# A change to a kernel

A Trainium2 kernel in raw Bass. Each change is traced through the code before it is run; then its result is given, and at the end why.

## The kernel

This version passes the check below. Parts that the changes do not touch are left out, as marked.

~~~python
from contextlib import ExitStack
import numpy as np
import concourse.bass as bass
from concourse import mybir
dt = mybir.dt
F32, F16, BF16, F8 = dt.float32, dt.float16, dt.bfloat16, dt.float8e4
I32, U16, U8 = dt.int32, dt.uint16, dt.uint8
ALU = mybir.AluOpType
ACT = mybir.ActivationFunctionType
AX = mybir.AxisListType
P = 128
BANK = 512
# ... lines 13 to 18 left out
EPS = 1e-5
FIXED = 4096.0
LT = 4
GATE_SCALE = 32.0
class Tally:
    def __init__(self, handle):
        self.handle, self.n = handle, 0
    def up(self):
        self.n += 1
        return 1
def build_program(nc, x, src, dst, et, g_w, g_ih, g_hh, g_bih, g_bhh, c_w0, c_b0, c_w1, c_b1,
                  r_w, r_self, m_win, m_bin, m_rw, m_rb, m_ww, m_wb, m_w1, m_b1, m_w2, m_b2,
                  m_cw, m_cb, m_wout, m_bout, out):
    N, D = x.shape
    E = src.shape[0]
    NT = -(-N // P)
    NP = NT * P
# ... lines 36 to 40 left out
    NC = NU * UW * WN
# ... lines 42 to 50 left out
    NCH = -(-NP // BANK)
    CUT = [P * (NT * k // NCH + (NT * k % NCH > 0)) for k in range(NCH + 1)]
    CH = [(a, min(b, N) - a) for a, b in zip(CUT, CUT[1:])]
# ... lines 54 to 62 left out
    NLAY, H = m_rw.shape[0], m_win.shape[1]
# ... lines 64 to 69 left out
    vec, act, pool, pe, sp = nc.vector, nc.scalar, nc.gpsimd, nc.tensor, nc.sync
    top = ExitStack()
    made = []
    def sem(name, ctx=top):
        return ctx.enter_context(nc.semaphore(name))
    def sbuf(ctx, name, shape, dtype):
        made.append(name)
        return ctx.enter_context(nc.sbuf_tensor(f"{name}_{len(made)}", shape, dtype))
# ... lines 78 to 81 left out
    def tiles_of(ch):
        return [(ch[0] // P + k, k) for k in range(-(-ch[1] // P))]
    def chunk_rows(ch):
        ts = tiles_of(ch)
        return P if len(ts) > 1 else rows_of(ts[0][0]), ts[0][0], len(ts)
    def chunk_of(i):
        return max(k for k in range(NCH) if CUT[k] <= i * P)
    def node_rows(ap):
        return ap[0:FULL, :].rearrange("(i p) f -> p i f", p=P), ap[FULL:N, :]
    steps = Tally(sem("dve_steps"))
    mark = {}
    def settle():
        vec.wait_ge(steps.handle, steps.n)
# ... lines 95 to 100 left out
    dinv_row = nc.dram_tensor("dinv_row", (N,), F32).ap()
# ... lines 102 to 104 left out
    bank = [psum[:, i * BANK:(i + 1) * BANK] for i in range(8)]
    A = sbuf(top, "counts", [P, NT, NC], F8)
# ... lines 107 to 110 left out
    xn = sbuf(top, "x_nodes", [P, NT, D], F32)
    ln_centered, ln_squared, ln_varied, ln_rooted = sem("ln_centered"), sem("ln_squared"), sem("ln_varied"), sem("ln_rooted")
    ln_scaled, ln_high, ln_low, rows_turned, rows_kept = sem("ln_scaled"), sem("ln_high"), sem("ln_low"), sem("rows_turned"), sem("rows_kept")
    ln_stages = {"n": 0, "split": 0, "rows": 0}
    class Norm:
        def __init__(self, ctx, hn, h16=None, residual=False, room=None):
            self.hn, self.h16, self.residual = hn, h16, residual
            if room is None:
                room = sbuf(ctx, "ln_sq", [P, 2 * LT * D], F32)[:]
            self.sq = [room[:, i * LT * D:(i + 1) * LT * D].rearrange("p (i f) -> p i f", f=D) for i in range(2)]
            self.st = sbuf(ctx, "ln_st", [P, 3, NT], F32)
            self.base, self.split = ln_stages["n"], ln_stages["split"]
            ln_stages["n"] += NGR
            ln_stages["split"] += NGR if h16 is not None else 0
# ... lines 125 to 130 left out
        def wide(self, g, k):
            s = GROUPS[g]
            return self.st[:, k, s, None].to_broadcast([P, s.stop - s.start, D])
        def dve(self, among=()):
            hn, st, h16 = self.hn, self.st, self.h16
            for x_ in range(NGR + 3):
# ... lines 137 to 151 left out
                if 0 <= x_ - 2 < NGR:
                    s = GROUPS[x_ - 2]
                    vec.wait_ge(ln_rooted, self.at(x_ - 2))
                    vec.reciprocal(st[:, 2, s], st[:, 2, s]).then_inc(steps.handle, steps.up())
                    settle()
                    vec.scalar_tensor_tensor(hn[:, s, :], hn[:, s, :], 0.0, self.wide(x_ - 2, 2), ALU.max, ALU.mult).then_inc(ln_scaled, 1)
                if 0 <= x_ - 3 < NGR:
                    g = x_ - 3
                    s = GROUPS[g]
                    if h16 is not None:
                        vec.wait_ge(ln_high, self.split_at(g))
                        vec.scalar_tensor_tensor(h16[:, 1, s, :], hn[:, s, :], FIXED, h16[:, 0, s, :], ALU.mult, ALU.subtract).then_inc(ln_low, 1)
                    if self.residual:
                        vec.wait_ge(ln_scaled, self.at(g))
                        vec.tensor_tensor(xn[:, s, :], xn[:, s, :], hn[:, s, :], ALU.add).then_inc(steps.handle, steps.up())
        def act(self, among=()):
            for x_ in range(NGR + 2):
                if x_ in among:
                    among[x_]()
                if x_ < NGR:
                    act.wait_ge(ln_centered, self.at(x_))
                    act.activation(self.square(x_), self.hn[:, GROUPS[x_], :], ACT.Square).then_inc(ln_squared, 1)
                if 0 <= x_ - 1 < NGR:
                    s = GROUPS[x_ - 1]
                    act.wait_ge(ln_varied, self.at(x_ - 1))
                    act.activation(self.st[:, 2, s], self.st[:, 1, s], ACT.Sqrt).then_inc(ln_rooted, 1)
                if 0 <= x_ - 2 < NGR and self.h16 is not None:
                    s = GROUPS[x_ - 2]
                    act.wait_ge(ln_scaled, self.at(x_ - 2))
                    act.activation(self.h16[:, 0, s, :], self.hn[:, s, :], ACT.Copy, scale=FIXED).then_inc(ln_high, 1)
        def pe_split(self, g):
            pe.wait_ge(ln_high, self.split_at(g))
            pe.wait_ge(ln_low, self.split_at(g))
    class Rows:
        def __init__(self, norm, ht):
            self.norm, self.ht, self.base = norm, ht, ln_stages["rows"]
            ln_stages["rows"] += NGR
        def last(self):
            return self.base + NGR
        def pe(self):
            for g, s in enumerate(GROUPS):
                pe.wait_ge(ln_scaled, self.norm.at(g))
                if g >= 2:
                    pe.wait_ge(rows_kept, self.base + g - 1)
                at = 0
                for i in range(s.start, s.stop):
                    r_ = rows_of(i)
                    m = pe.transpose(bank[6 + g % 2][:, at:at + r_], self.norm.hn[0:r_, i, :], ident[0:r_, 0:r_])
                    at += r_
                m.then_inc(rows_turned, 1)
        def act(self):
            for g, s in enumerate(GROUPS):
# ... lines 204 to 209 stand in the diff
        vec.tensor_scalar(work.bitcast(I32), work.bitcast(I32), 0x7F800000, None, ALU.bitwise_and).then_inc(steps.handle, steps.up())
        settle()
        vec.tensor_scalar(sc_.bitcast(I32), work.bitcast(I32), -1.0, float((127 + 14 + 127) << 23), ALU.mult, ALU.add).then_inc(steps.handle, steps.up())
        vec.tensor_scalar(inv_.bitcast(I32), work.bitcast(I32), float(14 << 23), None, ALU.subtract).then_inc(steps.handle, steps.up())
        settle()
    NL = g_w.shape[0]
    held = ExitStack()
    g_hn = sbuf(held, "g_hn", [P, NT, D], F32)
    g_h16 = sbuf(held, "g_h16", [P, 2, NT, D], F16)
    gfold = sbuf(held, "g_fold", [P, NL + 1, 3, D], F32)
# ... lines 220 to 222 left out
    early_room = xn[:].rearrange("p i f -> p (i f)").bitcast(F16)
    g_early = [early_room[:, 2 * BANK * k:2 * BANK * (k + 1)].rearrange("p (x n) -> p x n", x=2) for k in range(EARLY)]
    x_out, x_back = sem("x_out"), sem("x_back")
    AG_SCALE = GATE_SCALE / FIXED / COUNT_SCALE
    g_summed, g_summed_high, g_summed_low = (sem("g_" + n) for n in ("summed", "summed_high", "summed_low"))
# ... lines 228 to 233 left out
    with ExitStack() as c1:
# ... lines 235 to 244 left out
        with ExitStack() as c0:
# ... lines 246 to 262 left out
            norm = Norm(c0, g_hn, g_h16, residual=True)
# ... lines 264 to 521 left out
        for ci in range(EARLY):
# ... lines 523 to 534 left out
        def pe_counts():
# ... lines 536 to 554 left out
            for g in range(NG):
                q = g % 2
                ci, tiles = early_tiles(g)
# ... lines 558 to 631 left out
    deg_in, inv_out = sem("deg_in"), sem("inv_out")
    deg_rooted = sem("deg_rooted")
    class Degrees:
        def __init__(self, ctx):
            self.nd = sbuf(ctx, "nd", [EP, 3, N // EP], F32)
# ... lines 637 to 641 left out
        def act(self):
            act.wait_ge(steps.handle, mark["deg_more"])
            act.activation(self.nd[:, 1, :], self.nd[:, 1, :], ACT.Sqrt).then_inc(deg_rooted, 1)
        def dve(self):
            nd = self.nd
            vec.wait_ge(deg_in, 16)
            vec.tensor_scalar(nd[:, 1, :], nd[:, 0, :], 1.0, None, ALU.add).then_inc(steps.handle, steps.up())
            mark["deg_more"] = steps.n
            vec.tensor_scalar(nd[:, 2, :], nd[:, 0, :], 1.0, None, ALU.max).then_inc(steps.handle, steps.up())
            settle()
            vec.wait_ge(deg_rooted, 1)
            vec.reciprocal(nd[:, 1:3, :], nd[:, 1:3, :]).then_inc(steps.handle, steps.up())
            mark["inverses"] = steps.n
# ... lines 655 to 658 left out
    R = 4
# ... lines 660 to 662 left out
        j, i0, n_ = PIECES[n]
# ... lines 664 to 668 left out
    class Symmetric:
        def __init__(self, ctx):
            self.buf = [sbuf(ctx, f"sym_blocks{i}", [P, 2, SPAN * P], I32) for i in range(R)]
            self.pe_at = self.dve_at = 0
        def sp(self, among=()):
# ... lines 674 to 692 left out
        def pe_step(self, also=None):
# ... lines 694 to 696 left out
            k, bk = n % R, 6 + self.pe_at % 2
# ... lines 698 to 712 left out
        def dve_step(self):
# ... lines 714 to 716 left out
            k, bk = n % R, 6 + self.dve_at % 2
            vec.wait_ge(sym_turned, self.dve_at + 1)
            o = self.buf[k][:, :, b0 * P:(b0 + g) * P].bitcast(U16)
            t = bank[bk].rearrange("p (t x) -> p t x", t=2)[:, :, 0:g * P].bitcast(U16)
# ... lines 721 to 723 left out
        sem("g_" + n) for n in ("first_high", "first_low", "state_high", "state_low"))
    gate_max, gate_high = sem("gate_max"), sem("gate_high")
# ... lines 726 to 737 stand in the diff
            ht16 = g_hn[:].rearrange("p i f -> p (i f)").bitcast(F16)[:, 0:2 * N].rearrange("p (x n) -> p x n", x=2)
            rows = Rows(norm, ht)
            degrees = Degrees(c)
            ag16 = [sbuf(c, f"g_ag16{i}", [P, 2, BANK], F16) for i in range(2)]
# ... lines 742 to 747 stand in the diff
            def sp_gru():
                counts_out()
                degrees.sp()
                sym.sp(among={R + 2: sp_x_back})
# ... lines 752 to 757 left out
            def pe_gru():
                made = {"turned": 0}
                def other(bk):
                    if bk == BT and made["turned"]:
                        pe.wait_ge(g_low, made["turned"])
                def finish(l, ci):
                    pe.wait_ge(g_state, l * NCH + ci + 1)
                    sym.pe_bank_free(BT)
                    other(BT)
                    c_, cw = CH[ci]
                    pe_turn_to_nodes(BT, ht[:, c_:CUT[ci + 1]], CH[ci]).then_inc(g_turned, 1)
                    made["turned"] += 1
                def gate_b(l, ci):
                    n, q = l * NCH + ci, ci % 2
# ... lines 772 to 782 stand in the diff
                    m.then_inc(g_hidden, 1)
                def gate_c(l, ci):
                    n, q, cw = l * NCH + ci, ci % 2, CH[ci][1]
# ... lines 786 to 791 stand in the diff
                        m.then_inc(made_of, 1)
                def sum_tile(l, ci, i):
                    n, bk = l * NCH + ci, ci % 2
                    c_, cw = CH[ci]
                    if i == 0 and sums_before(n, ci) > 0:
                        pe.wait_ge(g_summed_low, sums_before(n, ci))
                    if l > 0 and i == tiles_of(CH[chunk_of(i)])[0][0]:
                        pe.wait_ge(g_low, (l - 1) * NCH + chunk_of(i) + 1)
                        pe.wait_ge(g_high, (l - 1) * NCH + chunk_of(i) + 1)
                    for part in range(2):
                        m = pe.matmul(bank[bk][:, 0:cw], h16[l % 2][:, part, i, :], A[:, i, c_:c_ + cw],
# ... lines 803 to 805 left out
                def sum_chunk(l, ci, gates_of=None):
                    for i in range(NT):
                        if l > 0 and ci == 0 and i == tiles_of(CH[LC - 1])[0][0]:
                            finish(l - 1, LC - 1)
                        if l > 0 and ci == 0 and i == tiles_of(CH[LC])[0][0]:
                            finish(l - 1, LC)
# ... lines 812 to 817 left out
                        for what in AMONG.get(i, ""):
                            if what == "S" and l > 0:
                                sym.pe_step(other)
                            if what == "b" and gates_of is not None:
                                gate_b(l, gates_of)
# ... lines 823 to 828 stand in the diff
                pe.wait_ge(rows_kept, rows.last())
                pe.wait_ge(gate_high, 1)
                pe.wait_ge(steps.handle, mark["gate_low"])
                sum_chunk(0, EARLY + 1, gates_of=0)
                for ci in range(1, NCH):
                    gate_b(0, ci)
                    for i, _ in tiles_of(CH[ci - 2]) if ci >= 2 else ():
                        sum_tile(1, 0, i)
                    sym.pe_step(other)
                    gate_c(0, ci)
                    finish(0, ci - 1)
                    sym.pe_step(other)
                for i, _ in tiles_of(CH[LC - 1]):
                    sum_tile(1, 0, i)
                finish(0, LC)
                for i, _ in tiles_of(CH[LC]):
                    sum_tile(1, 0, i)
                for l in range(1, NL):
# ... lines 847 to 862 stand in the diff
                    act.wait_ge(g_summed, n + 1)
                    if sums_before(n, ci) > 0:
                        act.wait_ge(g_input, sums_before(n, ci))
                    act.activation(ag16[q][:, 0, 0:cw], bank[q][:, 0:cw], ACT.Copy, scale=AG_SCALE).then_inc(g_summed_high, 1)
                def state_high(ci, made):
                    c_, cw = CH[ci]
                    act.activation(ht16[:, 0, c_:c_ + cw], ht[:, c_:c_ + cw], ACT.Copy, scale=GATE_SCALE).then_inc(made, 1)
                def gate_c(l, ci):
                    n, q, cw = l * NCH + ci, ci % 2, CH[ci][1]
                    act.wait_ge(g_reset, n + 1)
                    if before(n, ci) > 0:
                        act.wait_ge(g_state, before(n, ci))
                    act.activation(rr[q][:, 0:cw], bank[BR][:, 0:cw], ACT.Sigmoid, scale=unscale, bias=gb[:, 2, 0:1]).then_inc(g_reset_kept, 1)
                    act.wait_ge(g_update, n + 1)
                    act.activation(zz[q][:, 0:cw], bank[BZ][:, 0:cw], ACT.Sigmoid, scale=unscale, bias=gb[:, 2, 1:2]).then_inc(g_update_kept, 1)
                    act.wait_ge(g_gated_sum, n + 1)
                    act.activation(nn[q][:, 0:cw], tt[q][:, 0:cw], ACT.Tanh, scale=unscale, bias=gb[:, 0, 2:3]).then_inc(g_new, 1)
                def finish(l, ci):
                    if l == NL - 1:
                        return
                    n = l * NCH + ci
                    r_, i0, n_ = chunk_rows(CH[ci])
                    act.wait_ge(g_state, n + 1)
                    state_high(ci, g_state_high)
                    act.wait_ge(g_turned, n + 1)
                    act.activation(h16[(l + 1) % 2][0:r_, 0, i0:i0 + n_, :], bank[BT][0:r_, 0:n_ * P].rearrange("p (i f) -> p i f", f=D),
                                   ACT.Copy, scale=FIXED).then_inc(g_high, 1)
# ... lines 890 to 892 left out
                act.activation(gw16[:, 0], gfold[:], ACT.Copy, scale=gsc[:, 1:2]).then_inc(gate_high, 1)
                degrees.act()
                rows.act()
                gate_a(0, EARLY)
                act.wait_ge(rows_kept, rows.last())
                state_high(0, g_first_high)
                for ci in range(NCH):
                    if ci < LC:
                        state_high(ci + 1, g_first_high)
                    gate_c(0, ci)
                    if ci == 0:
                        gate_a(0, EARLY + 1)
                    if ci:
                        finish(0, ci - 1)
                finish(0, LC)
# ... lines 908 to 918 stand in the diff
                mark["gate_part_max"] = steps.n
                vec.wait_ge(gate_max, 1)
                vec.tensor_reduce(gsc[0:1, 0:1], bank[6][0:1, 0:P], axis=AX.X, op=ALU.max).then_inc(steps.handle, steps.up())
# ... lines 922 to 929 left out
                vec.scalar_tensor_tensor(gw16[:, 1], gfold[:], gsc[:, 1:2], gw16[:, 0], ALU.mult, ALU.subtract).then_inc(steps.handle, steps.up())
# ... lines 931 to 936 left out
                vec.memset(ht[:, N:NP], 0.0).then_inc(steps.handle, steps.up())
                vec.wait_ge(rows_kept, rows.last())
                def gate_a(l, ci):
                    n, q, cw = l * NCH + ci, ci % 2, CH[ci][1]
                    vec.wait_ge(g_summed_high, n + 1)
                    vec.scalar_tensor_tensor(ag16[q][:, 1, 0:cw], bank[q][:, 0:cw], AG_SCALE, ag16[q][:, 0, 0:cw], ALU.mult,
                                             ALU.subtract).then_inc(g_summed_low, 1)
                def first_low(ci):
                    vec.wait_ge(g_first_high, ci + 1)
                    state_low(ci, g_first_low)
                def state_low(ci, made):
# ... lines 948 to 963 stand in the diff
                    vec.wait_ge(g_update_kept, n + 1)
                    vec.tensor_tensor(t_, t_, z_, ALU.mult).then_inc(steps.handle, steps.up())
                    settle()
                    vec.tensor_tensor(h_, t_, n_, ALU.add).then_inc(g_state, 1)
                def finish(l, ci):
                    n = l * NCH + ci
                    r_, i0, n_ = chunk_rows(CH[ci])
                    s3 = bank[BT][0:r_, 0:n_ * P].rearrange("p (i f) -> p i f", f=D)
                    vec.wait_ge(g_turned, n + 1)
                    if l == NL - 1:
                        vec.wait_ge(x_back, 16)
                        o = xn[0:r_, i0:i0 + n_, :]
                        vec.tensor_tensor(o, o, s3, ALU.add).then_inc(g_low, 1)
                    else:
                        hi, lo = (h16[(l + 1) % 2][0:r_, part, i0:i0 + n_, :] for part in range(2))
                        vec.wait_ge(g_high, n + 1)
                        vec.scalar_tensor_tensor(lo, s3, FIXED, hi, ALU.mult, ALU.subtract).then_inc(g_low, 1)
                        vec.wait_ge(g_state_high, n + 1)
                        state_low(ci, g_state_low)
                def among(l, ci, gates_of=None):
                    for i in range(NT):
                        if l > 0 and ci == 0 and i == tiles_of(CH[LC - 1])[0][0]:
                            finish(l - 1, LC - 1)
                        if l > 0 and ci == 0 and i == tiles_of(CH[LC])[0][0]:
                            finish(l - 1, LC)
                        for what in AMONG.get(i, ""):
                            if what == "S":
                                sym.dve_step()
# ... lines 992 to 998 stand in the diff
                    if ci < LC:
# ... lines 1000 to 1054 stand in the diff
                    pe.wait_ge(c_again, ci + 1)
                    if ci >= 2:
                        pe.wait_ge(c_low, ci - 1)
                    pe_turn_to_nodes(6 + q, tt[q], CH[ci]).then_inc(c_turned, 1)
                def sum_chunk(second, ci):
                    bk = ci % 2
                    c_, cw = CH[ci]
                    if second and ci < 2:
                        pe.wait_ge(c_summed_kept, NCH - (NCH - 1 - ci) % 2)
                    elif ci >= 2:
                        pe.wait_ge(c_summed2_kept if second else c_summed_kept, ci - 1)
                    for i in range(NT):
                        if second:
                            if ci == 0:
                                for k in range(AHEAD, NCH):
                                    if i == tiles_of(CH[k - 1])[0][0]:
                                        again(k)
# ... lines 1072 to 1088 stand in the diff
                        pe.wait_ge(c_mixed_kept, ci - 1)
                    pe.matmul(bank[2 + q][:, 0:cw], w01[0][:], ag[q][:, 0:cw], start=True, stop=True).then_inc(c_mixed, 1)
                for ci in range(AHEAD):
                    again(ci)
                sum_chunk(True, 0)
                for ci in range(NCH):
                    if ci + 1 < NCH:
                        sum_chunk(True, ci + 1)
# ... lines 1097 to 1100 left out
                    pe.wait_ge(c_biased, ci + 1)
                    pe.wait_ge(c_added, ci - 1) if ci >= 2 else pe.wait_ge(c_low, NCH)
                    pe_turn_to_nodes(6 + q, oo[q], CH[ci]).then_inc(c_turned2, 1)
# ... lines 1104 to 1121 stand in the diff
                    act.activation(h16[0:r_, 0, i0:i0 + n_, :], bank[6 + ci % 2][0:r_, 0:n_ * P].rearrange("p (i f) -> p i f", f=D),
                                   ACT.Copy).then_inc(c_high, 1)
                for ci in range(NCH):
                    q, cw = ci % 2, CH[ci][1]
                    act.wait_ge(c_mixed2, ci + 1)
                    if ci >= 2:
# ... lines 1128 to 1135 stand in the diff
                    vec.tensor_tensor(y_, tt[ci % 2][:, 0:cw], dinv[:, c_:c_ + cw], ALU.mult).then_inc(c_scaled, 1)
                    vec.wait_ge(c_scaled, ci + 1)
                    vec.tensor_reduce(mx[:, ci:ci + 1], y_, axis=AX.X, op=ALU.max, apply_absolute_value=True).then_inc(steps.handle, steps.up())
                settle()
                vec.tensor_reduce(sc[:, 0:1], mx[:], axis=AX.X, op=ALU.max).then_inc(steps.handle, steps.up())
# ... lines 1141 to 1144 left out
                def scale_again(ci):
# ... lines 1146 to 1148 left out
                    vec.tensor_scalar(tt[ci % 2][:, 0:cw], yt[:, c_:c_ + cw], sc[:, 1:2], None, ALU.mult).then_inc(c_again, 1)
                for ci in range(AHEAD):
                    scale_again(ci)
                for ci in range(NCH):
# ... lines 1153 to 1155 left out
                    vec.tensor_tensor(lo, bank[6 + ci % 2][0:r_, 0:n_ * P].rearrange("p (i f) -> p i f", f=D), hi,
                                      ALU.subtract).then_inc(c_low, 1)
                    if ci + AHEAD < NCH:
                        scale_again(ci + AHEAD)
                for ci, (c_, cw) in enumerate(CH):
# ... lines 1161 to 1167 left out
                    vec.tensor_tensor(ag[q][:, 0:cw], ag[q][:, 0:cw], dinv[:, c_:c_ + cw], ALU.mult).then_inc(c_looped, 1)
# ... lines 1169 to 1179 left out
    r_masked, r_added, r_paired = (sem("r_" + n) for n in ("masked", "added", "paired"))
    r_summed, r_summed_kept, r_bytes, r_counted, r_counted_kept, r_inverse = (
        sem("r_" + n) for n in ("summed", "summed_kept", "bytes", "counted", "counted_kept", "inverse"))
    r_mixed, r_mixed_added, r_own, r_own_added = (sem("r_" + n) for n in ("mixed", "mixed_added", "own", "own_added"))
# ... lines 1184 to 1195 left out
    class Ready:
        def __init__(self, ctx):
            self.h2 = sbuf(ctx, "m_h", [P, NT, H], F32)
            self.hmax = sbuf(ctx, "m_hin", [P, -(-N // (BANK // 2))], F32)
            self.part = sbuf(ctx, "w_part", [P, 4, NLAY, 2], F32)
            self.wmax, self.wsc, self.winv, self.wwork = (sbuf(ctx, f"m_wmax{i}", [P, NM], F32) for i in range(4))
            self.b1 = sbuf(ctx, "m_b1", [P, NLAY, NSG * FB], F32)
            self.rw = sbuf(ctx, "m_rw", [P, NLAY, 2 * KB, NE + 1], F32)
            self.rb = sbuf(ctx, "m_rb", [P, NLAY, NE + 1], F32)
            self.wout = sbuf(ctx, "m_wo", [P, KB, D], F32)
            self.bout = sbuf(ctx, "m_bo", [P, D], F32)
            self.prio = sbuf(ctx, "m_prio", [P, NE], F32)
    def block_relations(ready):
# ... lines 1209 to 1211 left out
        UNITS = [(ch, h) for ch in CR for h in range(2)]
# ... lines 1213 to 1217 left out
        h2, part = ready.h2, ready.part
        with ExitStack() as c:
            hn = h2[:].rearrange("p i f -> p (i f)")[:, 0:NT * D].rearrange("p (i f) -> p i f", f=D)
# ... lines 1221 to 1226 left out
            h16 = sbuf(c, "r_h16", [P, 2, NT, D], F16)
            ht = sbuf(c, "r_ht", [P, N], F32)
# ... lines 1229 to 1236 left out
            norm = Norm(c, hn, h16, room=ags[:].rearrange("p k n -> p (k n)"))
# ... lines 1238 to 1273 left out
            def act_square(ci):
                n_ = input_tiles(ci)[1]
                act.wait_ge(steps.handle, mark["i_centered", ci])
                act.activation(i_sq[:, 0:n_, :], i_hn[:, 0:n_, :], ACT.Square).then_inc(i_normed, 1)
            def act_root(ci):
                n_ = input_tiles(ci)[1]
                act.wait_ge(steps.handle, mark["i_varied", ci])
                act.activation(i_st[:, 2, 0:n_], i_st[:, 1, 0:n_], ACT.Sqrt).then_inc(i_normed, 1)
# ... lines 1282 to 1285 left out
            def dve_input(ci, step):
                i0, n_ = input_tiles(ci)
                x_, hn_, st = xn[:, i0:i0 + n_, :], i_hn[:, 0:n_, :], i_st[:, :, 0:n_]
# ... lines 1289 to 1384 left out
            def pe_relations():
# ... lines 1386 to 1398 left out
                def unit_mixed(u, t):
                    ch, h = UNITS[u]
# ... lines 1401 to 1592 left out
    def block_experts(ready):
# ... lines 1594 to 1597 left out
        with ExitStack() as c:
# ... lines 1599 to 1609 left out
            with ExitStack() as c0:
                h16 = sbuf(c0, "m_h16", [P, 2, NT, H], F16)
# ... lines 1612 to 1687 left out
                def dve_layer(l):
# ... lines 1689 to 1736 left out
                    def route(ci):
# ... lines 1738 to 1748 left out
                        def wide(a):
                            return a[:, :, None].to_broadcast([R_, n_, NE])
# ... lines 1751 to 2091 left out
    def general_network():
# ... lines 2093 to 2104 left out
        def tiles(ci):
            return CG[ci][0] // P, CG[ci][1] // P
# ... lines 2107 to 2256 left out
        def normed(c, residual=False):
            hn = sbuf(c, "n_hn", [P, NT, D], F32)
            norm = Norm(c, hn, residual=residual)
# ... lines 2260 to 2264 left out
        def general_gru():
            with ExitStack() as c:
                hn = normed(c, residual=True)
                ht = sbuf(c, "n_ht", [P, NP], F32)
# ... lines 2269 to 2273 left out
                ag, mm, rr, zz, tt, nn = (sbuf(c, "n_" + n_, [P, BANK], F32) for n_ in ("ag", "mm", "rr", "zz", "tt", "nn"))
# ... lines 2275 to 2296 left out
                def pe_gates(l, c_, cw):
                    h_, m_ = ht[:, c_:c_ + cw], mm[:, 0:cw]
# ... lines 2299 to 2308 left out
                def dve_state(c_, cw):
                    h_, t_ = ht[:, c_:c_ + cw], tt[:, 0:cw]
# ... lines 2311 to 2316 left out
                NL = g_w.shape[0]
# ... lines 2318 to 2352 left out
        def general_gcn():
            with ExitStack() as c:
                hn = normed(c)
                dinv = by_node(c, "n_dinv", dinv_row)
# ... lines 2357 to 2359 left out
                ag, tt = (sbuf(c, "n_" + n_, [P, BANK], F32) for n_ in ("ag", "tt"))
# ... lines 2361 to 2397 left out
        def general_relations():
            with ExitStack() as c:
                hn = normed(c)
# ... lines 2401 to 2445 left out
        def general_experts():
            with ExitStack() as c:
# ... lines 2448 to 2464 left out
                with ExitStack() as c0:
                    hn = normed(c0)
# ... lines 2467 to 2643 left out
        def x_again():
            sp.wait_ge(x_out, 16)
            x_full, x_tail = node_rows(x)
            vec.memset(xn[:, NT - 1, :], 0.0).then_inc(steps.handle, steps.up())
            settle()
            barrier()
            fetch(xn[:, 0:NT - 1, :], x_full)
            fetch(xn[0:TAIL, NT - 1, :], x_tail)
# ... lines 2652 to 2658 left out
        general_relations()
        general_experts()
    def network():
# ... lines 2662 to 2669 stand in the diff
            block_experts(ready)
    ok = nc.values_load(flag[0:1, 0:1], min_val=0, max_val=1)
    steps_at_branch = steps.n
    ln_at_branch = dict(ln_stages)
    with nc.If(ok == 1):
        network()
    with nc.Else():
        steps.n = steps_at_branch
        ln_stages.update(ln_at_branch)
# ... lines 2679 to 2698 left out
~~~

## The check

Each version is built for the chip and then run in the instruction-level simulator with its race detector on. The run must end, and the outputs must be finite and agree with the reference within bounds. A version can fail by a data race, a semaphore race, a deadlock, NaN or inf, wrong values, a read of memory that it has not written, or a refusal by the build. The simulator fills memory that was never written with NaN and refuses most reads of bytes that still belong to an earlier tile. The race detector takes semaphore waits and drains, with what follows from them, as order. Queue order serves between TensorE's matmuls and transposes, except in the row-tile case below; on another engine it does not order a compute instruction's write after an earlier compute instruction's read, whatever the distance. It also counts as data races, when nothing orders them, two engines on one PSUM bank and 32-partition quadrant, reads included; two matmuls from different row tiles of one tiling mode into one bank and quadrant; and two Pool instructions in which different Q7 cores both read or both write the same 16 partitions, the cores being counted from each operand's start partition. A wait on an engine's compute instruction covers its earlier compute instructions. Most reads of SBUF or PSUM bytes last written under another tensor's name are refused, padding included.

## Change 1, to the kernel above

~~~diff
--- before.py
+++ after.py
@@ -204,6 +204,67 @@
                 n_ = min(s.stop * P, N) - s.start * P
                 act.wait_ge(rows_turned, self.base + g + 1)
                 act.activation(self.ht[:, s.start * P:s.start * P + n_], bank[6 + g % 2][:, 0:n_], ACT.Copy).then_inc(rows_kept, 1)
+    class ChunkNorm:
+        def __init__(self, ctx, h16):
+            self.h16 = h16
+            self.hn, self.sq = (sbuf(ctx, n_, [P, LT, D], F32) for n_ in ("ln_hn", "ln_sq"))
+            self.st = sbuf(ctx, "ln_st", [P, 3, LT], F32)
+            self.base, self.split = ln_stages["n"], ln_stages["split"]
+            ln_stages["n"] += NCH
+            ln_stages["split"] += NCH
+        def tiles(self, k):
+            i0, n_ = chunk_rows(CH[k])[1:]
+            return slice(i0, i0 + n_), n_
+        def wide(self, k, j):
+            n_ = self.tiles(k)[1]
+            return self.st[:, j, 0:n_, None].to_broadcast([P, n_, D])
+        def dve_center(self, k):
+            s, n_ = self.tiles(k)
+            m = self.st[:, 0, 0:n_]
+            vec.tensor_reduce(m, xn[:, s, :], axis=AX.X, op=ALU.add).then_inc(steps.handle, steps.up())
+            settle()
+            vec.tensor_scalar(m, m, 1.0 / D, None, ALU.mult).then_inc(steps.handle, steps.up())
+            settle()
+            vec.tensor_tensor(self.hn[:, 0:n_, :], xn[:, s, :], self.wide(k, 0), ALU.subtract).then_inc(ln_centered, 1)
+        def act_square(self, k):
+            n_ = self.tiles(k)[1]
+            act.wait_ge(ln_centered, self.base + k + 1)
+            act.activation(self.sq[:, 0:n_, :], self.hn[:, 0:n_, :], ACT.Square).then_inc(ln_squared, 1)
+        def dve_vary(self, k):
+            n_ = self.tiles(k)[1]
+            v = self.st[:, 1, 0:n_]
+            vec.wait_ge(ln_squared, self.base + k + 1)
+            vec.tensor_reduce(v, self.sq[:, 0:n_, :], axis=AX.X, op=ALU.add).then_inc(steps.handle, steps.up())
+            settle()
+            vec.tensor_scalar(v, v, 1.0 / D, EPS, ALU.mult, ALU.add).then_inc(ln_varied, 1)
+        def act_root(self, k):
+            n_ = self.tiles(k)[1]
+            act.wait_ge(ln_varied, self.base + k + 1)
+            act.activation(self.st[:, 2, 0:n_], self.st[:, 1, 0:n_], ACT.Sqrt).then_inc(ln_rooted, 1)
+        def dve_scale(self, k):
+            n_ = self.tiles(k)[1]
+            hn, r = self.hn[:, 0:n_, :], self.st[:, 2, 0:n_]
+            vec.wait_ge(ln_rooted, self.base + k + 1)
+            vec.reciprocal(r, r).then_inc(steps.handle, steps.up())
+            settle()
+            vec.scalar_tensor_tensor(hn, hn, 0.0, self.wide(k, 2), ALU.max, ALU.mult).then_inc(ln_scaled, 1)
+        def act_high(self, k):
+            s, n_ = self.tiles(k)
+            act.wait_ge(ln_scaled, self.base + k + 1)
+            act.activation(self.h16[:, 0, s, :], self.hn[:, 0:n_, :], ACT.Copy, scale=FIXED).then_inc(ln_high, 1)
+        def act_all(self, k):
+            self.act_square(k)
+            self.act_root(k)
+            self.act_high(k)
+        def dve_low(self, k):
+            s, n_ = self.tiles(k)
+            vec.wait_ge(ln_high, self.split + k + 1)
+            vec.scalar_tensor_tensor(self.h16[:, 1, s, :], self.hn[:, 0:n_, :], FIXED, self.h16[:, 0, s, :], ALU.mult,
+                                     ALU.subtract).then_inc(ln_low, 1)
+            vec.wait_ge(ln_low, self.split + k + 1)
+        def pe_split(self, k):
+            pe.wait_ge(ln_high, self.split + k + 1)
+            pe.wait_ge(ln_low, self.split + k + 1)
     def power_scale(m, sc_, inv_, work):
         vec.tensor_scalar(work, m, 1e-15, None, ALU.max).then_inc(steps.handle, steps.up())
         settle()
@@ -726,12 +787,24 @@
     g_hidden, g_reset, g_update, g_input = sem("g_hidden"), sem("g_reset"), sem("g_update"), sem("g_input")
     g_reset_kept, g_update_kept, g_new = sem("g_reset_kept"), sem("g_update_kept"), sem("g_new")
     g_gated, g_gated_sum, g_state, g_turned, g_high, g_low = (sem("g_" + n) for n in ("gated", "gated_sum", "state", "turned", "high", "low"))
+    def pe_next_sum(ci, tiles, norm_):
+        c_, cw = CH[ci]
+        for i in tiles:
+            if i == 0:
+                pe.wait_ge(g_summed_low, NL * NCH - (NCH - 1 - ci) % 2)
+            if i == tiles_of(CH[chunk_of(i)])[0][0]:
+                norm_.pe_split(chunk_of(i))
+            for part in range(2):
+                m = pe.matmul(bank[ci % 2][:, 0:cw], g_h16[:, part, i, :], A[:, i, c_:c_ + cw],
+                              start=(i == 0 and part == 0), stop=(i == NT - 1 and part == 1))
+        if tiles[-1] == NT - 1:
+            m.then_inc(c_summed, 1)
     def block_gru(sym):
         LC = NCH - 1
         BR, BZ, BI, BH, BT = 2, 3, 4, 5, 7
         PAIRS_OF = ((0, 0), (0, 1), (1, 0))
         assert NCH == EARLY + 2
-        AMONG = {1: "S", 3: "a", 4: "S", 6: "S", 7: "b", 9: "S", 11: "c", 13: "S", 16: "S", 19: "S", 22: "S"}
+        AMONG = {1: "S", 3: "a", 4: "S", 6: "S", 7: "b", 9: "S", 11: "c", 13: "Sd", 16: "S", 19: "S", 22: "S"}
         with ExitStack() as c:
             h16 = [g_h16, sbuf(c, "g_h16b", [P, 2, NT, D], F16)]
             ht = sbuf(c, "g_ht", [P, NP], F32)
@@ -742,6 +815,10 @@
             rr, zz, tt, nn = ([sbuf(c, f"g_{n_}{i}", [P, BANK], F32) for i in range(2)] for n_ in ("r", "z", "t", "n"))
             unscale, hidden_bias = gsc[:, 4:5], gsc[:, 5:6]
             gw16 = sbuf(c, "gate_w16", [P, 2, NL + 1, 3, D], F16)
+            next_norm = ChunkNorm(c, g_h16)
+            NORM_AT = {1: next_norm.dve_center, 7: next_norm.dve_vary, 16: next_norm.dve_scale, 20: next_norm.dve_low}
+            def normed_beside(l, ci):
+                return ci - 3 if l == NL - 1 and ci >= 3 else None
             def sp_x_back():
                 sp.wait_ge(g_input, EARLY)
                 sp.dma_start(xn[:].rearrange("p i f -> p (i f)"), xpark).then_inc(x_back, 16)
@@ -772,11 +849,9 @@
                     c_, cw = CH[ci]
                     pe.wait_ge(g_state_high, n - NCH + 1) if l else pe.wait_ge(g_first_high, ci + 1)
                     pe.wait_ge(g_state_low, n - NCH + 1) if l else pe.wait_ge(g_first_low, ci + 1)
-                    if n:
-                        pe.wait_ge(g_reset_kept, n)
-                        pe.wait_ge(g_update_kept, n)
-                        pe.wait_ge(g_gated_sum, n)
-                    for g, bk in enumerate((BR, BZ, BH)):
+                    for g, (bk, left) in enumerate(((BR, g_reset_kept), (BZ, g_update_kept), (BH, g_gated))):
+                        if n:
+                            pe.wait_ge(left, n)
                         for t, (wp, hp) in enumerate(PAIRS_OF):
                             m = pe.matmul(bank[bk][:, 0:cw], gw16[:, wp, NL, g, :], ht16[:, hp, c_:c_ + cw],
                                           start=(t == 0), stop=(bk == BH and t == 2))
@@ -786,6 +861,8 @@
                     pe.wait_ge(g_summed_high, n + 1)
                     pe.wait_ge(g_summed_low, n + 1)
                     for g, (bk, made_of) in enumerate(((BR, g_reset), (BZ, g_update), (BI, g_input))):
+                        if bk == BI and n:
+                            pe.wait_ge(g_gated_sum, n)
                         for t, (wp, hp) in enumerate(PAIRS_OF):
                             m = pe.matmul(bank[bk][:, 0:cw], gw16[:, wp, l, g, :], halves_of(n, ci)[:, hp, 0:cw],
                                           start=(bk == BI and t == 0), stop=(t == 2))
@@ -823,6 +900,19 @@
                             if what == "c" and gates_of is not None:
                                 gate_c(l, gates_of)
                         sum_tile(l, ci, i)
+                def last_gates():
+                    l = NL - 1
+                    t = [tiles_of(ch)[0][0] for ch in CH]
+                    gate_b(l, LC)
+                    finish(l, LC - 1)
+                    pe_next_sum(1 - LC % 2, range(0, 5), next_norm)
+                    gate_c(l, LC)
+                    pe_next_sum(1 - LC % 2, range(5, t[LC - 2]), next_norm)
+                    pe_next_sum(LC % 2, range(0, 8), next_norm)
+                    finish(l, LC)
+                    pe_next_sum(LC % 2, range(8, t[LC - 2]), next_norm)
+                    for ci in range(2):
+                        pe_next_sum(ci, range(t[LC - 2], t[LC]), next_norm)
                 sum_chunk(0, EARLY)
                 pe.wait_ge(steps.handle, mark["gate_scale"])
                 rows.pe()
@@ -847,16 +937,15 @@
                     for ci in range(NCH):
                         if ci < LC:
                             sum_chunk(l, ci + 1, gates_of=ci)
-                        else:
+                        elif l < NL - 1:
                             gate_b(l, ci)
                             gate_c(l, ci)
+                        else:
+                            last_gates()
                         if 0 < ci < LC:
                             finish(l, ci - 1)
                     if l < NL - 1:
                         sum_chunk(l + 1, 0)
-                    else:
-                        finish(l, LC - 1)
-                        finish(l, LC)
             def act_gru():
                 def gate_a(l, ci):
                     n, q, cw = l * NCH + ci, ci % 2, CH[ci][1]
@@ -908,11 +997,21 @@
                 for l in range(1, NL):
                     for ci in range(NCH):
                         gate_a(l, ci)
+                        beside = normed_beside(l, ci + 1) if ci < LC else None
+                        if beside is not None:
+                            next_norm.act_square(beside)
+                            next_norm.act_root(beside)
+                        if (l, ci) == (NL - 1, LC):
+                            next_norm.act_all(LC - 2)
                         gate_c(l, ci)
+                        if beside is not None:
+                            next_norm.act_high(beside)
                         if 0 < ci < LC:
                             finish(l, ci - 1)
                     finish(l, LC - 1)
                     finish(l, LC)
+                for k in (LC - 1, LC):
+                    next_norm.act_all(k)
             def dve_gru():
                 vec.tensor_reduce(gsc[:, 0:1], gfold[:].rearrange("p l b o -> p (l b o)"), axis=AX.X, op=ALU.max,
                                   apply_absolute_value=True).then_inc(steps.handle, steps.up())
@@ -948,16 +1047,19 @@
                     c_, cw = CH[ci]
                     vec.scalar_tensor_tensor(ht16[:, 1, c_:c_ + cw], ht[:, c_:c_ + cw], GATE_SCALE, ht16[:, 0, c_:c_ + cw], ALU.mult,
                                              ALU.subtract).then_inc(made, 1)
-                def gate_c(l, ci):
-                    n, q = l * NCH + ci, ci % 2
-                    c_, cw = CH[ci]
-                    h_, r_, z_, t_, n_ = ht[:, c_:c_ + cw], rr[q][:, 0:cw], zz[q][:, 0:cw], tt[q][:, 0:cw], nn[q][:, 0:cw]
+                def gated(l, ci):
+                    n, q, cw = l * NCH + ci, ci % 2, CH[ci][1]
+                    r_, t_ = rr[q][:, 0:cw], tt[q][:, 0:cw]
                     vec.wait_ge(g_reset_kept, n + 1)
                     vec.wait_ge(g_hidden, n + 1)
                     vec.scalar_tensor_tensor(t_, bank[BH][:, 0:cw], hidden_bias, r_, ALU.add, ALU.mult).then_inc(g_gated, 1)
                     vec.wait_ge(g_gated, n + 1)
                     vec.wait_ge(g_input, n + 1)
                     vec.tensor_tensor(t_, t_, bank[BI][:, 0:cw], ALU.add).then_inc(g_gated_sum, 1)
+                def state(l, ci):
+                    n, q = l * NCH + ci, ci % 2
+                    c_, cw = CH[ci]
+                    h_, z_, t_, n_ = ht[:, c_:c_ + cw], zz[q][:, 0:cw], tt[q][:, 0:cw], nn[q][:, 0:cw]
                     vec.wait_ge(g_new, n + 1)
                     vec.tensor_tensor(t_, h_, n_, ALU.subtract).then_inc(steps.handle, steps.up())
                     settle()
@@ -992,7 +1094,30 @@
                             if what == "a" and gates_of is not None:
                                 gate_a(l, gates_of)
                             if what == "c" and gates_of is not None:
-                                gate_c(l, gates_of)
+                                gated(l, gates_of)
+                            if what == "d" and gates_of is not None:
+                                state(l, gates_of)
+                        if i in NORM_AT and normed_beside(l, ci) is not None:
+                            NORM_AT[i](normed_beside(l, ci))
+                def last_gates():
+                    l = NL - 1
+                    gate_a(l, LC)
+                    next_norm.dve_center(LC - 2)
+                    finish(l, LC - 1)
+                    next_norm.dve_vary(LC - 2)
+                    next_norm.dve_scale(LC - 2)
+                    gated(l, LC)
+                    next_norm.dve_low(LC - 2)
+                    next_norm.dve_center(LC - 1)
+                    state(l, LC)
+                    next_norm.dve_vary(LC - 1)
+                    next_norm.dve_scale(LC - 1)
+                    finish(l, LC)
+                    next_norm.dve_low(LC - 1)
+                    next_norm.dve_center(LC)
+                    next_norm.dve_vary(LC)
+                    next_norm.dve_scale(LC)
+                    next_norm.dve_low(LC)
                 gate_a(0, EARLY)
                 first_low(0)
                 for ci in range(NCH):
@@ -1000,55 +1125,57 @@
                         first_low(ci + 1)
                     if ci:
                         sym.dve_step()
-                    gate_c(0, ci)
+                    gated(0, ci)
                     if ci == 0:
+                        state(0, ci)
                         gate_a(0, EARLY + 1)
-                    if ci:
+                    else:
                         finish(0, ci - 1)
                         sym.dve_step()
+                        state(0, ci)
                 finish(0, LC)
                 for l in range(1, NL):
                     for ci in range(NCH):
                         if ci < LC:
                             among(l, ci + 1, gates_of=ci)
+                        elif l < NL - 1:
+                            gate_a(l, ci)
+                            gated(l, ci)
+                            state(l, ci)
                         else:
-                            gate_a(l, ci)
-                            gate_c(l, ci)
+                            last_gates()
                         if 0 < ci < LC:
                             finish(l, ci - 1)
                     if l < NL - 1:
                         among(l + 1, 0)
-                    else:
-                        finish(l, LC - 1)
-                        finish(l, LC)
             dve_gru()
             act_gru()
             pe_gru()
             sp_gru()
             assert sym.pe_at == sym.dve_at == len(STEPS)
             barrier()
+        return next_norm
     c_in, c_summed, c_summed_kept, c_mixed, c_mixed_kept = (sem("c_" + n) for n in ("in", "summed", "summed_kept", "mixed", "mixed_kept"))
     c_scaled, c_again, c_turned, c_high, c_low = (sem("c_" + n) for n in ("scaled", "again", "turned", "high", "low"))
     c_summed2, c_summed2_kept, c_looped, c_mixed2, c_biased, c_turned2, c_added = (
         sem("c_" + n) for n in ("summed2", "summed2_kept", "looped", "mixed2", "biased", "turned2", "added"))
-    def block_gcn():
+    def block_gcn(norm):
         AHEAD = 2
         with ExitStack() as c:
-            hn, h16 = g_hn, g_h16
+            h16 = g_h16
             yt = sbuf(c, "c_yt", [P, N], F32)
             dinv = sbuf(c, "c_dinv", [P, N], F32)
             w01 = [sbuf(c, f"c_w{i}", [P, D], F32) for i in range(2)]
             b01 = sbuf(c, "c_b", [P, 2], F32)
             mx = sbuf(c, "c_mx", [P, NCH], F32)
             sc = sbuf(c, "c_sc", [P, 4], F32)
-            norm = Norm(c, hn, h16)
             ag, tt, oo = ([sbuf(c, f"c_{n_}{i}", [P, BANK], F32) for i in range(2)] for n_ in ("ag", "t", "o"))
-            C_IN = 80
+            C_IN = 64
             def sp_gcn():
                 sp.dma_start(w01[0][:], c_w0).then_inc(c_in, 16)
                 sp.dma_start(w01[1][:], c_w1).then_inc(c_in, 16)
                 sp.wait_ge(inv_out, 32)
-                sp.dma_start(dinv[:], bass.AP(dinv_row.tensor, 0, [[0, P], [1, N]])).then_inc(c_in, 16)
+                sp.dma_start(dinv[:], bass.AP(dinv_row.tensor, 0, [[0, P], [1, N]])).then_inc(deg_in, 16)
             def pe_gcn():
                 def again(ci):
                     q, cw = ci % 2, CH[ci][1]
@@ -1072,17 +1199,17 @@
                             if i == tiles_of(CH[chunk_of(i)])[0][0]:
                                 pe.wait_ge(c_high, chunk_of(i) + 1)
                                 pe.wait_ge(c_low, chunk_of(i) + 1)
-                        elif i % LT == 0:
-                            norm.pe_split(i // LT)
                         for part in range(2):
                             m = pe.matmul(bank[bk][:, 0:cw], h16[:, part, i, :], A[:, i, c_:c_ + cw],
                                           start=(i == 0 and part == 0), stop=(i == NT - 1 and part == 1))
                     m.then_inc(c_summed2 if second else c_summed, 1)
-                sum_chunk(False, 0)
-                pe.wait_ge(c_in, C_IN)
+                for ci in range(2):
+                    pe_next_sum(ci, range(tiles_of(CH[NCH - 1])[0][0], NT), norm)
                 for ci in range(NCH):
-                    if ci + 1 < NCH:
-                        sum_chunk(False, ci + 1)
+                    if ci + 2 < NCH:
+                        sum_chunk(False, ci + 2)
+                    if ci == 0:
+                        pe.wait_ge(c_in, C_IN)
                     q, cw = ci % 2, CH[ci][1]
                     pe.wait_ge(c_summed_kept, ci + 1)
                     if ci >= 2:
@@ -1104,18 +1231,23 @@
             def act_gcn():
                 act.dma_start(b01[:, 0:1], c_b0.rearrange("(p a) -> p a", a=1)).then_inc(c_in, 16)
                 act.dma_start(b01[:, 1:2], c_b1.rearrange("(p a) -> p a", a=1)).then_inc(c_in, 16)
-                norm.act()
-                act.wait_ge(c_in, C_IN)
-                for ci in range(NCH):
+                def summed(ci):
                     q, cw = ci % 2, CH[ci][1]
                     act.wait_ge(c_summed, ci + 1)
                     if ci >= 2:
                         act.wait_ge(c_mixed, ci - 1)
                     act.activation(ag[q][:, 0:cw], bank[q][:, 0:cw], ACT.Copy, scale=1.0 / FIXED / COUNT_SCALE).then_inc(c_summed_kept, 1)
+                summed(0)
+                summed(1)
+                act.wait_ge(c_in, C_IN)
+                for ci in range(NCH):
+                    q, cw = ci % 2, CH[ci][1]
                     act.wait_ge(c_mixed, ci + 1)
                     if ci >= 2:
                         act.wait_ge(c_scaled, ci - 1)
                     act.activation(tt[q][:, 0:cw], bank[2 + q][:, 0:cw], ACT.Identity, bias=b01[:, 0:1]).then_inc(c_mixed_kept, 1)
+                    if ci + 2 < NCH:
+                        summed(ci + 2)
                 for ci in range(NCH):
                     r_, i0, n_ = chunk_rows(CH[ci])
                     act.wait_ge(c_turned, ci + 1)
@@ -1128,8 +1260,7 @@
                         act.wait_ge(c_turned2, ci - 1)
                     act.activation(oo[q][:, 0:cw], bank[2 + q][:, 0:cw], ACT.Identity, bias=b01[:, 1:2]).then_inc(c_biased, 1)
             def dve_gcn():
-                norm.dve()
-                vec.wait_ge(c_in, C_IN)
+                vec.wait_ge(deg_in, 32)
                 for ci, (c_, cw) in enumerate(CH):
                     y_ = yt[:, c_:c_ + cw]
                     vec.wait_ge(c_mixed_kept, ci + 1)
@@ -2662,8 +2793,7 @@
         with ExitStack() as c:
             with ExitStack() as c0:
                 sym = Symmetric(c0)
-                block_gru(sym)
-                block_gcn()
+                block_gcn(block_gru(sym))
             held.close()
             ready = Ready(c)
             block_relations(ready)
~~~

### Trace

1. The hunks in order.
 - `ChunkNorm`: per-chunk layer norm on `xn`, with its own `hn`, `sq` and `st`, on the `ln_*` semaphores.
 - `pe_next_sum`: GCN sums into banks 0 and 1 from `g_h16`, incrementing `c_summed`; `AMONG[13]` gains "d".
 - `next_norm`, `NORM_AT` and `normed_beside` (chunk `ci - 3`).
 - PE `gate_b`/`gate_c`: waits split per bank (2, 3, 5, 4).
 - PE `last_gates` replaces the last gates and finishes of layer NL-1.
 - ACT: norm steps beside the gates.
 - DVE: `gate_c` split into `gated` and `state`; `NORM_AT` calls; DVE `last_gates`; layer 0 reordered.
 - GCN: `Norm` gone, `C_IN` 64, `dinv` counted on `deg_in`, sums two ahead, ACT order changed. `network` passes the norm on.

2. Semaphore counts of `ChunkNorm`. The bases come from `ln_stages`, then NCH is added to both counts. Chunk k waits for base + k + 1, and each stage increments once per chunk in order. DVE order per chunk is center, vary, scale, low; ACT order is square, root, high. These agree.

3. Buffer reuse inside the norm, k to k+1.
 - `hn`: center(k+1) writes after low(k). `vec.wait_ge(ln_low, self.split + k + 1)` covers that read, and low(k) waited for `ln_high`, covering ACT's read.
 - `sq`: square(k+1) waits for `ln_centered`, an instruction later on DVE than the reduce of vary(k).
 - `st[0]`: read by center(k); DVE has since waited for `ln_squared`, which follows `ln_centered`.
 - `st[1]`: vary(k+1) waits for a square later than root(k).
 - `st[2]`: root(k+1) waits for `ln_varied`, later than scale(k).
 All closed. Every intermediate is written under its own name first.

4. PSUM in the gates. `gate_b` writes BR after `g_reset_kept` n, BZ after `g_update_kept` n, and BH after `g_gated` n, which marks DVE's read of BH. BI is first written in `gate_c`, after `g_gated_sum` n, which marks DVE's read of BI. Closed.
 Reuse of `tt[q]`: gated(ci) writes what state(ci-2) last read. DVE's finish(ci-2) waited for `g_turned`, which follows PE's wait on `g_state`, and precedes gated(ci). Closed.

5. Deadlock in layer 0, ci = 1. DVE runs gated(1), finish(0), state(1). Finish(0) needs `g_turned` 1, which PE issues after `gate_c(0,1)`; PE there needs only `g_gated_sum` of chunk 0. It also needs `g_high`, which ACT issues after tanh(1), and that needs `g_gated_sum` of chunk 1, already issued by gated(1). No cycle.

6. Deadlock beside layer NL-1. In `among(l, c)` DVE runs center(c-3) at i=1, gate_a at 3, vary at 7, gated at 11, state at 13, scale at 16, low at 20. ACT runs gate_a, square, root, gate_c, high. Each needs only earlier items of the other. In `last_gates`, ACT's `act_all(LC-2)` needs scale(LC-2), which DVE issues before gated(LC). PE's first next sums need splits 0 to LC-3, issued in `among`. PE's finish(LC) needs state(LC), which has no wait on the later PE sums. No cycle.

7. `pe_next_sum` banks. With ci of the parity opposite to LC, `NL * NCH - (NCH - 1 - ci) % 2` gives NL·NCH - 1, chunk LC-1's evacuation. With LC's parity it is NL·NCH. DVE's `g_summed_low` follows ACT's `g_summed_high`, so both readers are covered. The sum starts at i=0 and ends at NT-1 after the barrier, with c_summed raised for 0 and then 1. Closed.

8. `g_h16` is written by `act_high` while the last layer sums from `h16[l % 2]`. With an even NL the last layer reads `g_h16b` and the earlier readers are covered by `g_summed`. With an odd NL this would race. The value of NL is not printed, so nothing is claimed.

9. Reads of `xn`. DVE's last-layer finish does `vec.tensor_tensor(o, o, s3, ALU.add).then_inc(g_low, 1)` on `xn`. `dve_center(k)` begins with `vec.tensor_reduce(m, xn[:, s, :], ...)` with no wait before it. Does any wait between them cover the write? `settle()` counts only `steps`, and the first one in center comes after this read.

10. Trip c = LC+0 into `last_gates`: the loop at ci = LC-1 runs `among(l, LC)` and then finish(l, LC-2). At ci = LC, DVE runs `gate_a(l, LC)` and then `next_norm.dve_center(LC - 2)`. The only wait between is `g_summed_high` of chunk LC. That comes from ACT after PE's `sum_chunk(l, LC)`, which PE issues before its own finish(LC-2). ACT does not wait for `g_low` in the last layer. So nothing orders the write of `xn` chunk LC-2 before the reduce. Only one instruction stands between them on DVE.

11. The `among` trips, first c = 3, k = 0. Finish(l,0) ends the previous iteration; i=0 does nothing; i=1 runs `sym.dve_step()` and then center(0). Could the step's wait on `sym_turned` cover it? PE's `other(bk)` waits for `g_low` only when bk is 7. Each chunk has eight "S" entries and layer 0 has two per chunk, so if every slot consumes one step, `pe_at` is even at i=1, giving bank 6 and no such wait. Some lines of the steps are left out, so this trip is less sure than step 10, which has no step between.

12. Is queue order enough on VectorE? The check says semaphore waits and drains are order and gives queue order only to TensorE. The Trainium skill's VectorE page says the drain does not make a same-engine read after a write safe. It also reports that one intervening op removed the staleness on the chip, so silicon might return good values here. The detector's stated rule grants no such credit, and the kernel itself waits before such reads, for example `vec.wait_ge(ln_scaled, self.at(g))`.

13. The later centers. center(LC-1) follows finish(LC-1) with `settle()` in vary and scale between. center(LC) follows finish(LC) with low(LC-1) and its wait on its own `ln_low` between. Both covered; only the chunks up to LC-2 are exposed.

14. The GCN. `C_IN` is two SP and two ACT loads, 64. `dinv` brings `deg_in` to 32 after the earlier 16 that was already consumed, and only DVE reads it. PE sums ci+2 after `c_summed_kept` ci+1; ACT's summed(ci+2) waits for `c_mixed` ci+1. No cycle. The returned norm is used only for `pe_split`, so its freed buffers do not matter.

15. Growth in the GRU scope is about 4 KiB per partition; the total cannot be formed.

16. Weighing: the counts, banks and queues close. The unguarded read of `xn` by `dve_center(LC - 2)` after finish(LC-2) does not, on any schedule. The forecast is a data race on `xn` between two VectorE instructions. The remaining doubt is whether the detector lets one intervening instruction serve as order.

Verdict before the run: it fails with a data race (chance of passing: 24 in 100).

### Result

The version failed with a data race.

~~~text
RaceCondition: Single-core race (core 0)
READ(x_nodes_6) without proper synchronization with prior op WRITE(x_nodes_6) which is DVE instruction #663, but this READ is only synchronized with DVE instructions through #662.
Prior Instruction I-5592 : DVE TensorTensor wait:S[x_back]>=16 out=[dt.float32@x_nodes_6_set:[[3200, 128], [1, 512]]] in=[dt.float32@x_nodes_6_set:[[3200, 128], [1, 512]], dt.float32@psum_set+3584:[[4096, 128], [1, 512]]] op=AluOpType.add  update:S[g_low]++1
[cut]
~~~

## Trying a fix

Steps 9 to 11 hold the fault: DVE #663 adds 512 columns of bank 7 (3584) into xn from its start, so it is chunk 0's finish; dve_center(0) reads that with order through #662 only. A wait on g_low inside dve_center guards every chunk.

~~~diff
--- before.py
+++ after.py
@@ -220,4 +220,5 @@
             return self.st[:, j, 0:n_, None].to_broadcast([P, n_, D])
         def dve_center(self, k):
+            vec.wait_ge(g_low, (NL - 1) * NCH + k + 1)
             s, n_ = self.tiles(k)
             m = self.st[:, 0, 0:n_]
~~~

Each finish raises g_low once, in chunk order, so (NL - 1) * NCH + k + 1 is the count after the last layer's finish of chunk k. VectorE issues that finish before every center of k, in among and in last_gates, so the wait cannot block itself. It adds no buffer and no increment. The remaining risk is a later fault, mainly in the reordered GCN or a left-out line, that the stopped run never reached. Chance of passing: 77 in 100.

The patched version passed the check.

The pass confirms that the wait on `g_low` clears the race and that nothing it hid, the GCN included, fails; the patched version was not run on a chip. The patch cures the fault. It gives up only overlap between a chunk's add and its center. For chunks `LC - 1` and `LC` the wait adds no order that step 13 had not found. A wait in the last-layer branch of `finish` would also serve, not run.

## Why change 1 failed

The deciding rule, from the message and the VectorE page of the Trainium skill, is that queue order does not make a same-engine read after a write safe. `dve_center`'s first `settle()` comes only after its read.

In the kernel before the change, `norm.dve()` ran after `barrier()`.

Chip harm is unclear: that page measured stale reads between consecutive instructions and none with one instruction between, and the read's neighbour is cut. Not run.

The trace in hindsight. Step 9 found the cause and step 12 applied the rule. The pair reported is likely step 11's `dve_center(0)`, which that step held less sure on left-out `sym` lines. Step 16 led with `dve_center(LC - 2)`, whose chunk has 3 tiles, 384 wide, so it is not the reported write; that pair was unguarded too, and met later. The patched version guards both.

Step 5, "PE there needs only `g_gated_sum` of chunk 0", is false: `gate_c` also waits for `g_summed_high` and `g_summed_low` at n + 1; the sums of the `EARLY` chunks, counted before `block_gru`, must already meet them, since `gate_a(0, EARLY)` itself waits for a count of `EARLY + 1`.
Step 11, "layer 0 has two per chunk", is false: chunk 0 has none; parity holds.
Step 4, "gated(ci) writes what state(ci-2) last read", is false for chunks 0 and 1 of a later layer: `q` is `ci % 2` and `NCH` is 7, so chunk 0 reuses the `tt` of the previous layer's chunk `LC`, and chunk 1 that of `LC - 1`. The order holds, since VectorE runs `finish` of both before `gated(l, 0)`.

The results do not settle step 16's doubt about one intervening instruction: how many stand between the reported pair is not printed. Step 8's odd `NL` stays open, not run.

To carry over. When work that once began after a barrier is moved beside the instructions that produce its input, check that each first read is ordered after the write by a wait (on the producer's semaphore or on that of a later compute instruction of its engine) or an explicit drain, or by what follows from them, even when both run on VectorE.
